# A change to a kernel

A Trainium2 kernel in Tile for eight cores. Each change is traced through the code before it is run; then its result is given, and at the end why.

## The inputs

From the reference program:

~~~python
kernel_name = 'mk_seq_preln_d1_jaxref_r8_0c9815'
~~~

The reference program's inputs, by name, type and shape, before any split over the cores:

~~~text
L0_attn_x: bfloat16 [1, 2048, 256]
L0_attn_Wq: bfloat16 [256, 256]
L0_attn_Wk: bfloat16 [64, 256]
L0_attn_Wv: bfloat16 [64, 256]
L0_attn_Wp: bfloat16 [256, 256]
L0_ffn_gate_w: bfloat16 [16, 256]
L0_ffn_w_gate_up: bfloat16 [16, 256, 352]
L0_ffn_w_down: bfloat16 [16, 176, 256]
L0_ffn_shared_gate_up: bfloat16 [256, 704]
L0_ffn_shared_down: bfloat16 [352, 256]
~~~

## The kernel

This version passes the check below.

~~~python
import numpy as np
import concourse.bass as bass
from concourse import mybir
BF = mybir.dt.bfloat16
F32 = mybir.dt.float32
U32 = mybir.dt.uint32
AF = mybir.ActivationFunctionType
OP = mybir.AluOpType
NC = 8
T = 64
EPS = 1e-5
RATE = [(0, 0), (0, 1), (1, 1), (1, 1)]
def input_shard_spec():
    return {}
def _np_bf16():
    import ml_dtypes
    return ml_dtypes.bfloat16
def _tables():
    half = 8
    inv = 1.0 / 10000.0 ** (np.arange(half) / half)
    tab = np.zeros((NC, 128, 1040), np.float64)
    def rope(tok):
        ang = tok[None, :] * inv[np.arange(16) % 8][:, None]
        return np.cos(ang), np.sin(ang)
    for c in range(NC):
        kt = 256 * c + np.arange(256)
        qt = 8 * np.arange(256) + c
        for o, tok in ((0, kt), (512, qt)):
            cs, sn = rope(tok)
            for h in range(4):
                tab[c, 32 * h : 32 * h + 16, o : o + 256] = cs
                tab[c, 32 * h : 32 * h + 16, o + 256 : o + 512] = sn
        tab[c, :, 1024:1040] = np.arange(128)[:, None] <= (8 * np.arange(16) + c)[None, :]
    return tab.astype(_np_bf16())
def _consts():
    ident = np.eye(128)
    rot = np.zeros((128, 128))
    sel = np.zeros((128, 128))
    for h in range(4):
        for d in range(8):
            rot[32 * h + d + 8, 32 * h + d] = -1.0
            rot[32 * h + d, 32 * h + d + 8] = 1.0
        sel[32 * h + 16, 32 * h : 32 * h + 32] = 1.0
    ones_row = np.zeros((128, 1))
    ones_row[16::32] = 1.0
    iota = np.tile(np.arange(16)[None, :], (128, 1))
    return np.concatenate([ident, rot, sel, ones_row, iota, np.zeros((128, 15))], 1).astype(_np_bf16())
def _units(ci):
    ga, gb = 4 * ci, 4 * ci + 4
    sizes = [(j, 16 * (gb - j)) for j in range(ga, gb)]
    full = [(j, 64) for j in range(ga)]
    units = []
    units.append([sizes[0], sizes[1], sizes[3]])
    rest = [sizes[2]]
    for i in range(0, len(full), 2):
        units.append(full[i : i + 2])
    units.insert(1, rest)
    out = []
    for u in units:
        o, lst = 0, []
        for j, n in u:
            lst.append((j, n, o))
            o += n
        out.append(lst)
    return out
def kernel(tc, ins, outs):
    nc = tc.nc
    x = ins["L0_attn_x"]
    out = outs[0]
    groups = [list(range(NC))]
    tab_d = nc.inline_tensor(_tables(), name="ropetab")
    con_d = nc.inline_tensor(_consts(), name="consts")
    from contextlib import ExitStack
    with ExitStack() as es:
        sb = es.enter_context(tc.sbuf_pool(name="sb", bufs=1))
        wk = es.enter_context(tc.sbuf_pool(name="wk", bufs=2))
        ptp = es.enter_context(tc.sbuf_pool(name="ptp", bufs=3))
        ps_s = es.enter_context(tc.psum_pool(name="ps_s", bufs=2))
        ps_a = es.enter_context(tc.psum_pool(name="ps_a", bufs=1))
        ps_f = es.enter_context(tc.psum_pool(name="ps_f", bufs=2))
        ps_y = es.enter_context(tc.psum_pool(name="ps_y", bufs=1))
        xf = x[0, :, :]
        pid_s = nc.sync.partition_id()
        pid_a = nc.scalar.partition_id()
        x_kv = sb.tile([128, 2, 256], BF, name="x_kv")
        nc.sync.dma_start(
            out=x_kv[:],
            in_=xf.rearrange("(c a p) d -> c p a d", c=8, a=2)[bass.ds(pid_s, 1)].rearrange("c p a d -> (c p) a d"),
        )
        wkp = sb.tile([128, 256], BF, name="wkp")
        nc.vector.memset(wkp[:], 0.0)
        wqp = sb.tile([128, 4, 256], BF, name="wqp")
        nc.vector.memset(wqp[:], 0.0)
        con = sb.tile([128, 416], BF, name="con")
        nc.gpsimd.dma_start(out=con[:], in_=con_d[:, :])
        wv = sb.tile([64, 256], BF, name="wv")
        tab = sb.tile([128, 1040], BF, name="tab")
        nc.scalar.dma_start(out=tab[:], in_=tab_d[bass.ds(pid_a, 1)].rearrange("c p f -> (c p) f"))
        for h in range(4):
            (nc.gpsimd if h % 2 else nc.scalar).dma_start(
                out=wkp[32 * h : 32 * h + 16, :], in_=ins["L0_attn_Wk"][16 * h : 16 * h + 16, :]
            )
        nc.gpsimd.dma_start(out=wv[:], in_=ins["L0_attn_Wv"][:, :])
        x_q = sb.tile([128, 2, 256], BF, name="x_q")
        nc.sync.dma_start(
            out=x_q[:],
            in_=xf.rearrange("(a r c) d -> c r a d", a=2, c=8)[bass.ds(pid_s, 1)].rearrange("c r a d -> (c r) a d"),
        )
        for h in range(4):
            nc.sync.dma_start(
                out=wqp[32 * h : 32 * h + 16, :, :],
                in_=ins["L0_attn_Wq"][64 * h : 64 * h + 64, :].rearrange("(g d) c -> d g c", d=16),
            )
        wp = sb.tile([128, 2, 256], BF, name="wp")
        nc.sync.dma_start(out=wp[:], in_=ins["L0_attn_Wp"].rearrange("(a p) c -> p a c", p=128))
        gw = sb.tile([16, 256], BF, name="gw")
        nc.sync.dma_start(out=gw[:], in_=ins["L0_ffn_gate_w"][:, :])
        xr = sb.tile([128, 4, 256], BF, name="xr")
        for hf in range(2):
            nc.sync.dma_start(
                out=xr[64 * hf : 64 * hf + 64, :, :],
                in_=xf.rearrange("(a r c) d -> c r a d", a=4, c=8)[bass.ds(pid_s, 1)].rearrange(
                    "c r a d -> (c r) a d"
                ),
            )
        ident, irot = con[:, 0:128], con[:, 0:256]
        onesp = con[:, 384:385]
        iota16 = con[:, 385:401]
        mhalf = sb.tile([128, 1], F32, name="mhalf")
        nc.gpsimd.memset(mhalf[:], -0.5)
        pay = sb.tile([128, 400], BF, name="pay")
        nc.gpsimd.memset(pay[:, 256:400], 1.0)
        def layernorm(xin, rows, xn_out):
            st = wk.tile([128, 6], F32, name="st")
            mv = wk.tile([128, 2], F32, name="mv")
            nc.vector.bn_stats(out=st[:rows], in_=xin)
            nc.vector.bn_aggr(out=mv[:rows], in_=st[:rows])
            nc.vector.tensor_scalar(
                out=mv[:rows, 1:2], in0=mv[:rows, 1:2], scalar1=EPS, scalar2=1.0, op0=OP.add, op1=OP.mult
            )
            rs = wk.tile([128, 1], F32, name="rs")
            nc.gpsimd.tensor_tensor(out=rs[:rows], in0=mv[:rows, 1:2], in1=mhalf[:rows], op=OP.pow)
            nc.vector.tensor_scalar(
                out=xn_out, in0=xin, scalar1=mv[:rows, 0:1], scalar2=rs[:rows], op0=OP.subtract, op1=OP.mult
            )
        wkA = sb.tile([128, 2, 256], BF, name="wkA")
        wvT = sb.tile([128, 2, 64], BF, name="wvT")
        pwk = ps_s.tile([128, 2, 512], F32, name="pwk", tag="S")
        for k in range(2):
            nc.tensor.matmul(
                pwk[:, 0, 256 * k : 256 * k + 256],
                lhsT=wkp[:, 128 * k : 128 * k + 128],
                rhs=irot,
                start=True,
                stop=True,
                skip_group_check=True,
            )
        for k in range(2):
            nc.tensor.matmul(
                pwk[:, 1, 64 * k : 64 * k + 64],
                lhsT=wv[:, 128 * k : 128 * k + 128],
                rhs=ident[0:64, 0:64],
                start=True,
                stop=True,
                skip_group_check=True,
            )
        nc.scalar.copy(out=wkA[:].rearrange("p k f -> p (k f)"), in_=pwk[:, 0, :])
        nc.scalar.copy(out=wvT[:].rearrange("p k f -> p (k f)"), in_=pwk[:, 1, 0:128])
        xkn = sb.tile([128, 2, 256], BF, name="xkn")
        for a in range(2):
            layernorm(x_kv[:, a, :], 128, xkn[:, a, :])
        xkT = sb.tile([128, 2, 256], BF, name="xkT")
        px = ps_f.tile([128, 2, 256], BF, name="px", tag="F")
        for a in range(2):
            for k in range(2):
                nc.tensor.transpose(
                    out=px[:, k, 128 * a : 128 * a + 128], in_=xkn[:, a, 128 * k : 128 * k + 128], identity=ident
                )
        nc.scalar.copy(out=xkT[:], in_=px[:])
        pkv = ps_s.tile([128, 2, 512], F32, name="pkv", tag="S")
        for r in range(2):
            for k in range(2):
                nc.tensor.matmul(
                    pkv[:, 0, 256 * r : 256 * r + 256],
                    lhsT=wkA[:, k, 128 * r : 128 * r + 128],
                    rhs=xkT[:, k, :],
                    start=k == 0,
                    stop=k == 1,
                    skip_group_check=True,
                )
        for a in range(2):
            for k in range(2):
                nc.tensor.matmul(
                    pkv[:, 1, 64 * a : 64 * a + 64],
                    lhsT=xkT[:, k, 128 * a : 128 * a + 128],
                    rhs=wvT[:, k, :],
                    start=k == 0,
                    stop=k == 1,
                    skip_group_check=True,
                )
        kc = sb.tile([128, 2, 256], F32, name="kc")
        nc.vector.tensor_tensor(
            out=kc[:].rearrange("p r f -> p (r f)"), in0=pkv[:, 0, :], in1=tab[:, 0:512], op=OP.mult
        )
        nc.vector.scalar_tensor_tensor(
            out=pay[:, 0:256], in0=kc[:, 0, :], scalar=onesp, in1=kc[:, 1, :], op0=OP.add, op1=OP.add
        )
        nc.scalar.copy(
            out=pay[:, 256:392].rearrange("p (a h d) -> p a h d", a=2, h=4)[:, :, :, 0:16],
            in_=pkv[:, 1, 0:128].rearrange("p (a h d) -> p a h d", a=2, h=4),
        )
        every = sb.tile([128, 8, 400], BF, name="every")
        with tc.collective(replica_groups=groups, shared_outs=[every[:]], sems=1) as cc:
            (recv,) = cc.sems
            inc = cc.remote_dma_broadcast_einops(every[:], pay[:], remote_sem=recv, repeat="R p f -> S p R f")
            cc.wait_inc(recv, inc, acquire=[every[:]])
        wqA = sb.tile([128, 2, 4, 256], BF, name="wqA")
        for k in range(2):
            pwq = ps_s.tile([128, 2, 512], F32, name="pwq", tag="S")
            for g in range(4):
                nc.tensor.matmul(
                    pwq[:, g // 2, 256 * (g % 2) : 256 * (g % 2) + 256],
                    lhsT=wqp[:, g, 128 * k : 128 * k + 128],
                    rhs=irot,
                    start=True,
                    stop=True,
                    skip_group_check=True,
                )
            d = wqA[:, k].rearrange("p g f -> p (g f)").rearrange("p (b f) -> p b f", b=2)
            if k == 0:
                nc.scalar.copy(out=d, in_=pwq[:])
            else:
                nc.vector.tensor_copy(out=d, in_=pwq[:])
        xqn = sb.tile([128, 2, 256], BF, name="xqn")
        for a in range(2):
            layernorm(x_q[:, a, :], 128, xqn[:, a, :])
        xqT = sb.tile([128, 2, 256], BF, name="xqT")
        pxq = ps_f.tile([128, 2, 256], BF, name="pxq", tag="F")
        for a in range(2):
            for k in range(2):
                nc.tensor.transpose(
                    out=pxq[:, k, 128 * a : 128 * a + 128], in_=xqn[:, a, 128 * k : 128 * k + 128], identity=ident
                )
        nc.scalar.copy(out=xqT[:], in_=pxq[:])
        qT = sb.tile([128, 4, 256], BF, name="qT")
        for a in range(2):
            asl = slice(128 * a, 128 * a + 128)
            pq = ps_s.tile([128, 2, 512], F32, name="pq", tag="S")
            for r in range(2):
                for g in range(4):
                    for k in range(2):
                        nc.tensor.matmul(
                            pq[:, r, 128 * g : 128 * g + 128],
                            lhsT=wqA[:, k, g, 128 * r : 128 * r + 128],
                            rhs=xqT[:, k, asl],
                            start=k == 0,
                            stop=k == 1,
                            skip_group_check=True,
                        )
            qq = wk.tile([128, 2, 4, 128], F32, name="qq")
            for r in range(2):
                tb = tab[:, 512 + 256 * r + 128 * a : 512 + 256 * r + 128 * a + 128]
                nc.vector.tensor_tensor(
                    out=qq[:, r],
                    in0=pq[:, r, :].rearrange("p (g t) -> p g t", g=4),
                    in1=tb.unsqueeze(1).broadcast_to([128, 4, 128]),
                    op=OP.mult,
                )
            nc.gpsimd.tensor_tensor(out=qT[:, :, asl], in0=qq[:, 0], in1=qq[:, 1], op=OP.add)
        wpp = sb.tile([128, 2, 4, 4, 16], BF, name="wpp")
        for a in range(2):
            nc.gpsimd.tensor_copy(
                out=wpp[:, a].rearrange("p g h d -> p h g d"),
                in_=wp[:, a, :].rearrange("p (h g d) -> p h g d", h=4, g=4),
            )
        pw3 = ps_f.tile([128, 2, 256], BF, name="pw3", tag="F")
        for b in range(2):
            for a in range(2):
                nc.tensor.transpose(
                    out=pw3[:, b, 128 * a : 128 * a + 128],
                    in_=wpp[:, a].rearrange("p g h d -> p (g h d)")[:, 128 * b : 128 * b + 128],
                    identity=ident,
                )
        wpT = sb.tile([128, 2, 256], BF, name="wpT")
        nc.vector.tensor_copy(out=wpT[:], in_=pw3[:])
        pw4 = ps_f.tile([128, 2, 16], BF, name="pw4", tag="F")
        for k in range(2):
            nc.tensor.transpose(out=pw4[:, k, :], in_=gw[:, 128 * k : 128 * k + 128], identity=ident[0:16, 0:16])
        gwT = sb.tile([128, 2, 16], BF, name="gwT")
        nc.vector.tensor_copy(out=gwT[:], in_=pw4[:])
        wgu = sb.tile([128, 2, 16, 352], BF, name="wgu")
        sgu = sb.tile([128, 2, 704], BF, name="sgu")
        wd = sb.tile([128, 2, 13, 256], BF, name="wd")
        tok = every[0:1, 7, 0:1]
        for t in (wgu[0:1, 0, 0, 0:1], sgu[0:1, 0, 0:1], wd[0:1, 0, 0, 0:1]):
            nc.gpsimd.tensor_copy(out=t, in_=tok)
        wgv = ins["L0_ffn_w_gate_up"].rearrange("e (k p) j -> k p e j", k=2)
        for q in range(2):
            for hf in range(2):
                for k in range(2):
                    nc.sync.dma_start(
                        out=wgu[:, k, 8 * hf + 4 * q : 8 * hf + 4 * q + 4, :],
                        in_=wgv[k, :, 8 * hf + 4 * q : 8 * hf + 4 * q + 4, :],
                    )
        nc.sync.dma_start(out=sgu[:], in_=ins["L0_ffn_shared_gate_up"].rearrange("(k p) j -> p k j", k=2))
        wdn = ins["L0_ffn_w_down"].rearrange("e j h -> (e j) h").rearrange("(f s p) h -> p f s h", f=2, p=128)
        sdn = ins["L0_ffn_shared_down"]
        for hf in range(2):
            nc.sync.dma_start(out=wd[:, hf, 0:11, :], in_=wdn[:, hf])
            nc.sync.dma_start(out=wd[:, hf, 11, :], in_=sdn[176 * hf : 176 * hf + 128, :])
            nc.sync.dma_start(out=wd[0:48, hf, 12, :], in_=sdn[176 * hf + 128 : 176 * hf + 176, :])
        mask = tab[:, 1024:1040]
        acc2 = ps_a.tile([128, 2, 4, T], F32, name="acc2")
        nc.vector.memset(acc2[:], 0.0)
        def qk_pair(ci, u, pt, hp):
            q0 = T * ci
            tot = 4 * sum(n for _, n, _ in u)
            s = ps_s.tile([128, 2, 512], F32, name="s", tag="S")
            for j, n, o in u:
                for i in range(2):
                    h = 2 * hp + i
                    hs = slice(32 * h, 32 * h + 32)
                    nc.tensor.matmul(
                        s[:, i, 4 * o : 4 * o + 4 * n].rearrange("p (g n) -> p g n", g=4),
                        lhsT=every[hs, j // 2, 128 * (j % 2) : 128 * (j % 2) + 128],
                        rhs=qT[hs, :, q0 + T - n : q0 + T],
                        start=True,
                        stop=True,
                        skip_group_check=True,
                        tile_position=(32 * h, 0),
                    )
            nc.scalar.activation(
                out=pt[:, 2 * hp : 2 * hp + 2, 0:tot], in_=s[:, :, 0:tot], func=AF.Exp, scale=0.25
            )
            for j, n, o in u:
                if j >= 4 * ci:
                    v = pt[:, 2 * hp : 2 * hp + 2, 4 * o : 4 * o + 4 * n].rearrange("p h (g n) -> p h g n", g=4)
                    v = v[:, :, :, 0:16]
                    nc.gpsimd.tensor_tensor(
                        out=v,
                        in0=v,
                        in1=mask.unsqueeze(1).unsqueeze(1).broadcast_to([128, 2, 4, 16]),
                        op=OP.mult,
                    )
        def av(ci, u, pt, first):
            acc = acc2[:, ci % 2]
            for j, n, o in u:
                vb = 256 + 68 * (j % 2)
                for h in range(4):
                    nc.tensor.matmul(
                        acc[32 * h : 32 * h + 17, :, T - n : T],
                        lhsT=every[:, j // 2, vb + 17 * h : vb + 17 * h + 17],
                        rhs=pt[:, h, 4 * o : 4 * o + 4 * n].rearrange("p (g n) -> p g n", g=4),
                        start=first,
                        stop=False,
                        skip_group_check=True,
                        tile_position=(0, 32 * h),
                    )
                first = False
        def ffn(ci):
            last = ci == 3
            small = nc.vector if last else nc.gpsimd
            accS = wk.tile([128, 4, T], BF, name="accS")
            nc.vector.tensor_copy(out=accS[:], in_=acc2[:, ci % 2])
            yield
            pat = ps_y.tile([64, 4, 128], BF, name="pat", tag="Y")
            for g in range(4):
                nc.tensor.transpose(out=pat[:, g, :], in_=accS[:, g, :], identity=ident)
            pv4 = pat[:].rearrange("p g (h s) -> p g h s", s=32)
            rec = wk.tile([64, 4, 4], F32, name="rec")
            nc.vector.reciprocal(out=rec[:], in_=pv4[:, :, :, 16])
            on = wk.tile([64, 4, 4, 16], BF, name="on")
            nc.vector.tensor_tensor(
                out=on[:],
                in0=pv4[:, :, :, 0:16],
                in1=rec[:].unsqueeze(3).broadcast_to([64, 4, 4, 16]),
                op=OP.mult,
            )
            yield
            pon = ps_y.tile([128, 2, T], BF, name="pon", tag="Y")
            onf = on[:].rearrange("p g h d -> p (g h d)")
            for b in range(2):
                nc.tensor.transpose(out=pon[:, b, :], in_=onf[:, 128 * b : 128 * b + 128], identity=ident[0:64, 0:64])
            oT = wk.tile([128, 2, T], BF, name="oT")
            nc.vector.tensor_copy(out=oT[:], in_=pon[:])
            yield
            pp = ps_y.tile([128, 256], F32, name="pp", tag="Y")
            for b in range(2):
                for hf in range(2):
                    nc.tensor.matmul(
                        pp[64 * hf : 64 * hf + 64, :],
                        lhsT=oT[:, b, :],
                        rhs=wpT[:, b, :],
                        start=b == 0,
                        stop=b == 1,
                        skip_group_check=True,
                        tile_position=(0, 64 * hf),
                    )
            x2 = wk.tile([128, 256], F32, name="x2")
            nc.vector.tensor_tensor(out=x2[:], in0=pp[:], in1=xr[:, ci, :], op=OP.add)
            xn = wk.tile([128, 256], BF, name="xn")
            layernorm(x2[:], 128, xn[:])
            yield
            px2 = ps_y.tile([128, 2, 128], BF, name="px2", tag="Y")
            for k in range(2):
                nc.tensor.transpose(out=px2[:, k, :], in_=xn[:, 128 * k : 128 * k + 128], identity=ident)
            xnT = wk.tile([128, 2, 128], BF, name="xnT")
            nc.vector.tensor_copy(out=xnT[:], in_=px2[:])
            yield
            cs = wk.tile([128, 9], F32, name="cs")
            hh = wk.tile([128, 9, 176], BF, name="hh")
            hf2 = hh[:].rearrange("p e j -> p (e j)")
            hT = wk.tile([128, 13, 128], BF, name="hT")
            def gateup(i, dst):
                for k in range(2):
                    for hf in range(2):
                        if i < 8:
                            rhs = wgu[:, k, 8 * hf + i, :]
                        else:
                            rhs = sgu[:, k, :].rearrange("p (u f j) -> p u f j", u=2, f=2)[:, :, hf, :]
                        nc.tensor.matmul(
                            dst[64 * hf : 64 * hf + 64, :],
                            lhsT=xnT[:, k, 64 * hf : 64 * hf + 64],
                            rhs=rhs,
                            start=k == 0,
                            stop=k == 1,
                            skip_group_check=True,
                            tile_position=(0, 64 * hf),
                        )
            def tanh(i0, c, src):
                th = wk.tile([128, 2, 176], BF, name="th", tag="th")
                nc.scalar.activation(out=th[:, 0:c], in_=src[:, 0:c, 0:176], func=AF.Tanh, scale=0.5)
                return th
            def hmul(i0, c, src, th):
                a1 = wk.tile([128, 2, 176], BF, name="a1", tag="a1")
                nc.vector.scalar_tensor_tensor(
                    out=a1[:, 0:c], in0=th[:, 0:c], scalar=1.0, in1=src[:, 0:c, 0:176], op0=OP.add, op1=OP.mult
                )
                for i in range(c):
                    nc.vector.scalar_tensor_tensor(
                        out=hh[:, i0 + i, :],
                        in0=a1[:, i],
                        scalar=cs[:, i0 + i : i0 + i + 1],
                        in1=src[:, i, 176:352],
                        op0=OP.mult,
                        op1=OP.mult,
                    )
            def hidT(s0, s1):
                ptt = ps_y.tile([128, 5, 128], BF, name="ptt", tag="Y")
                for s in range(s0, s1):
                    w = min(128, 1584 - 128 * s)
                    nc.tensor.transpose(out=ptt[0:w, s - s0, :], in_=hf2[:, 128 * s : 128 * s + w], identity=ident)
                if s1 == 13:
                    nc.vector.tensor_copy(out=hT[:, s0:12, :], in_=ptt[:, 0 : 12 - s0, :])
                    nc.vector.tensor_copy(out=hT[0:48, 12, :], in_=ptt[0:48, 12 - s0, :])
                else:
                    nc.vector.tensor_copy(out=hT[:, s0:s1, :], in_=ptt[:, 0 : s1 - s0, :])
            def router():
                plg = ps_y.tile([128, 16], F32, name="plg", tag="Y")
                for k in range(2):
                    nc.tensor.matmul(plg[:], lhsT=xnT[:, k, :], rhs=gwT[:, k, :], start=k == 0, stop=k == 1)
                lg = wk.tile([128, 16], F32, name="lg")
                nc.vector.tensor_copy(out=lg[:], in_=plg[:])
                mx = wk.tile([128, 8], F32, name="mx")
                mi = wk.tile([128, 8], U32, name="mi")
                nc.vector.max(out=mx[:], in_=lg[:])
                nc.vector.max_index(out=mi[:], in_max=mx[:], in_values=lg[:])
                nm = wk.tile([128, 1], F32, name="nm")
                small.tensor_scalar(out=nm[:], in0=mx[:, 0:1], scalar1=-1.0, scalar2=None, op0=OP.mult)
                ex = wk.tile([128, 16], F32, name="ex")
                sm = wk.tile([128, 1], F32, name="sm")
                nc.scalar.activation(out=ex[:], in_=lg[:], func=AF.Exp, bias=nm[:], accum_out=sm[:])
                mf = wk.tile([128, 2], F32, name="mf")
                small.tensor_copy(out=mf[:], in_=mi[:, 0:2])
                oh = wk.tile([128, 16], F32, name="oh")
                nc.vector.tensor_scalar(out=oh[:], in0=iota16, scalar1=mf[:, 0:1], scalar2=None, op0=OP.is_equal)
                oh2 = wk.tile([128, 16], F32, name="oh2")
                nc.vector.scalar_tensor_tensor(
                    out=oh2[:], in0=iota16, scalar=mf[:, 1:2], in1=oh[:], op0=OP.is_equal, op1=OP.add
                )
                rs2 = wk.tile([128, 1], F32, name="rs2")
                nc.vector.reciprocal(out=rs2[:], in_=sm[:])
                ex2 = wk.tile([128, 16], F32, name="ex2")
                small.tensor_scalar(
                    out=ex2[:], in0=ex[:], scalar1=rs2[:], scalar2=0.5, op0=OP.mult, op1=OP.mult
                )
                nc.gpsimd.memset(cs[:, 8:9], 0.5)
                for hf in range(2):
                    ps = slice(64 * hf, 64 * hf + 64)
                    small.tensor_tensor(
                        out=cs[ps, 0:8],
                        in0=ex2[ps, 8 * hf : 8 * hf + 8],
                        in1=oh2[ps, 8 * hf : 8 * hf + 8],
                        op=OP.mult,
                    )
            if last:
                batches = [(0, 1), (1, 2), (3, 2), (5, 2), (7, 2)]
            else:
                batches = [(i, 1) for i in range(9)]
            prev = None
            tdone = 0
            for bi, (i0, c) in enumerate(batches):
                if last:
                    pg = ps_s.tile([128, 2, 512], F32, name="pg", tag="S")
                else:
                    pg = ps_f.tile([128, 1, 512], F32, name="pg", tag="F")
                for i in range(c):
                    gateup(i0 + i, pg[:, i, 0:352])
                if bi == 0:
                    router()
                if prev is not None:
                    hmul(*prev)
                    have = 176 * prev[0]
                    if have >= 512 * (tdone + 1):
                        hidT(4 * tdone, 4 * tdone + 4)
                        tdone += 1
                th = tanh(i0, c, pg)
                prev = (i0, c, pg, th)
                yield
            hmul(*prev)
            while tdone < 2:
                hidT(4 * tdone, 4 * tdone + 4)
                tdone += 1
            yield
            hidT(8, 13)
            yield
            y = ps_y.tile([128, 256], F32, name="y", tag="Y")
            for s in range(13):
                w = min(128, 1584 - 128 * s)
                for hf in range(2):
                    nc.tensor.matmul(
                        y[64 * hf : 64 * hf + 64, :],
                        lhsT=hT[0:w, s, 64 * hf : 64 * hf + 64],
                        rhs=wd[0:w, hf, s, :],
                        start=s == 0,
                        stop=s == 12,
                        skip_group_check=True,
                        tile_position=(0, 64 * hf),
                    )
            f1 = wk.tile([64, 256], F32, name="f1")
            nc.vector.tensor_tensor(out=f1[:], in0=y[0:64], in1=x2[0:64], op=OP.add)
            fin = wk.tile([64, 256], BF, name="fin")
            nc.vector.tensor_tensor(out=fin[:], in0=f1[:], in1=y[64:128], op=OP.add)
            rc = sb.tile([64, 8, 256], BF, name="rc%d" % ci)
            with tc.collective(replica_groups=groups, shared_outs=[rc[:]], sems=1) as cc:
                (rv,) = cc.sems
                inc = cc.remote_dma_broadcast_einops(rc[:], fin[:], remote_sem=rv, repeat="R p f -> S p R f")
                cc.wait_inc(rv, inc, acquire=[rc[:]])
            r0 = 512 * ci
            nc.sync.dma_start(
                out=out[0, r0 : r0 + 512, :].rearrange("(r c) e -> r c e", c=8),
                in_=rc[:],
            )
        with tc.manual_schedule(
            engines={mybir.EngineType.PE, mybir.EngineType.Activation, mybir.EngineType.DVE}
        ):
            pend = []
            def fill(n):
                while n and pend:
                    try:
                        next(pend[0])
                        n -= 1
                    except StopIteration:
                        pend.pop(0)
            prev = None
            for ci in range(4):
                for ui, u in enumerate(_units(ci)):
                    pt = ptp.tile([128, 4, 512], BF, name="pt")
                    qk_pair(ci, u, pt, 0)
                    fill(RATE[ci][0])
                    qk_pair(ci, u, pt, 1)
                    if prev is not None:
                        av(*prev)
                        if prev[0] != ci:
                            pend.append(ffn(prev[0]))
                            fill(1)
                    fill(RATE[ci][1])
                    prev = (ci, u, pt, ui == 0)
            av(*prev)
            pend.append(ffn(3))
            fill(1000)
~~~

## The check

Each version is built for the chip and then run in the instruction-level simulator with its race detector on. The run must end, and the outputs must be finite and agree with the reference within bounds. A version can fail by a data race, a semaphore race, a deadlock, NaN or inf, wrong values, a read of memory that it has not written, or a refusal by the build. The simulator fills memory that was never written with NaN and refuses most reads of bytes that still belong to an earlier tile. Tile gives a tile its slot at its first write; tiles of one tag take their slots in the order in which the code first writes them, while other ready work may be reordered; a deadlock over slots is found when the kernel is built. The race detector takes semaphore waits and drains, with what follows from them, as order. Queue order serves between TensorE's matmuls and transposes, except in the row-tile case below; on another engine it does not order a compute instruction's write after an earlier compute instruction's read, whatever the distance. It also counts as data races, when nothing orders them, two engines on one PSUM bank and 32-partition quadrant, reads included; two matmuls from different row tiles of one tiling mode into one bank and quadrant; and two Pool instructions in which different Q7 cores both read or both write the same 16 partitions, the cores being counted from each operand's start partition. A wait on an engine's compute instruction covers its earlier compute instructions. Most reads of SBUF or PSUM bytes last written under another tensor's name are refused, padding included.

## Change 1, to the kernel above

~~~diff
--- before.py
+++ after.py
@@ -79,42 +79,46 @@
         ps_a = es.enter_context(tc.psum_pool(name="ps_a", bufs=1))
         ps_f = es.enter_context(tc.psum_pool(name="ps_f", bufs=2))
         ps_y = es.enter_context(tc.psum_pool(name="ps_y", bufs=1))
+        es.enter_context(tc.manual_schedule())
         xf = x[0, :, :]
+        wkp = sb.tile([128, 256], BF, name="wkp")
+        nc.vector.memset(wkp[:], 0.0)
+        wqp = sb.tile([128, 4, 256], BF, name="wqp")
+        nc.vector.memset(wqp[:], 0.0)
+        mhalf = sb.tile([128, 2], F32, name="mhalf")
+        nc.gpsimd.memset(mhalf[:], -0.5)
+        pay = sb.tile([128, 400], BF, name="pay")
+        nc.gpsimd.memset(pay[:, 256:400], 1.0)
+        con = sb.tile([128, 416], BF, name="con")
+        nc.scalar.dma_start(out=con[:], in_=con_d[:, :])
+        nc.scalar.dma_start(
+            out=wkp[:].rearrange("(h s) c -> h s c", s=32)[:, 0:16, :],
+            in_=ins["L0_attn_Wk"].rearrange("(h d) c -> h d c", d=16),
+        )
         pid_s = nc.sync.partition_id()
-        pid_a = nc.scalar.partition_id()
         x_kv = sb.tile([128, 2, 256], BF, name="x_kv")
         nc.sync.dma_start(
             out=x_kv[:],
             in_=xf.rearrange("(c a p) d -> c p a d", c=8, a=2)[bass.ds(pid_s, 1)].rearrange("c p a d -> (c p) a d"),
         )
-        wkp = sb.tile([128, 256], BF, name="wkp")
-        nc.vector.memset(wkp[:], 0.0)
-        wqp = sb.tile([128, 4, 256], BF, name="wqp")
-        nc.vector.memset(wqp[:], 0.0)
-        con = sb.tile([128, 416], BF, name="con")
-        nc.gpsimd.dma_start(out=con[:], in_=con_d[:, :])
         wv = sb.tile([64, 256], BF, name="wv")
+        nc.scalar.dma_start(out=wv[:], in_=ins["L0_attn_Wv"][:, :])
+        for h in range(4):
+            (nc.scalar if h < 2 else nc.sync).dma_start(
+                out=wqp[32 * h : 32 * h + 16, :, :],
+                in_=ins["L0_attn_Wq"][64 * h : 64 * h + 64, :].rearrange("(g d) c -> d g c", d=16),
+            )
         tab = sb.tile([128, 1040], BF, name="tab")
-        nc.scalar.dma_start(out=tab[:], in_=tab_d[bass.ds(pid_a, 1)].rearrange("c p f -> (c p) f"))
-        for h in range(4):
-            (nc.gpsimd if h % 2 else nc.scalar).dma_start(
-                out=wkp[32 * h : 32 * h + 16, :], in_=ins["L0_attn_Wk"][16 * h : 16 * h + 16, :]
-            )
-        nc.gpsimd.dma_start(out=wv[:], in_=ins["L0_attn_Wv"][:, :])
+        nc.sync.dma_start(out=tab[:], in_=tab_d[bass.ds(pid_s, 1)].rearrange("c p f -> (c p) f"))
         x_q = sb.tile([128, 2, 256], BF, name="x_q")
         nc.sync.dma_start(
             out=x_q[:],
             in_=xf.rearrange("(a r c) d -> c r a d", a=2, c=8)[bass.ds(pid_s, 1)].rearrange("c r a d -> (c r) a d"),
         )
-        for h in range(4):
-            nc.sync.dma_start(
-                out=wqp[32 * h : 32 * h + 16, :, :],
-                in_=ins["L0_attn_Wq"][64 * h : 64 * h + 64, :].rearrange("(g d) c -> d g c", d=16),
-            )
         wp = sb.tile([128, 2, 256], BF, name="wp")
-        nc.sync.dma_start(out=wp[:], in_=ins["L0_attn_Wp"].rearrange("(a p) c -> p a c", p=128))
+        nc.scalar.dma_start(out=wp[:], in_=ins["L0_attn_Wp"].rearrange("(a p) c -> p a c", p=128))
         gw = sb.tile([16, 256], BF, name="gw")
-        nc.sync.dma_start(out=gw[:], in_=ins["L0_ffn_gate_w"][:, :])
+        nc.scalar.dma_start(out=gw[:], in_=ins["L0_ffn_gate_w"][:, :])
         xr = sb.tile([128, 4, 256], BF, name="xr")
         for hf in range(2):
             nc.sync.dma_start(
@@ -126,22 +130,27 @@
         ident, irot = con[:, 0:128], con[:, 0:256]
         onesp = con[:, 384:385]
         iota16 = con[:, 385:401]
-        mhalf = sb.tile([128, 1], F32, name="mhalf")
-        nc.gpsimd.memset(mhalf[:], -0.5)
-        pay = sb.tile([128, 400], BF, name="pay")
-        nc.gpsimd.memset(pay[:, 256:400], 1.0)
-        def layernorm(xin, rows, xn_out):
-            st = wk.tile([128, 6], F32, name="st")
-            mv = wk.tile([128, 2], F32, name="mv")
-            nc.vector.bn_stats(out=st[:rows], in_=xin)
-            nc.vector.bn_aggr(out=mv[:rows], in_=st[:rows])
+        identF = sb.tile([128, 128], F32, name="identF")
+        nc.gpsimd.tensor_copy(out=identF[:], in_=ident)
+        mask = tab[:, 1024:1040]
+        acc2 = ps_a.tile([128, 2, 4, T], F32, name="acc2")
+        nc.vector.memset(acc2[:], 0.0)
+        def ln_stats(xin, n):
+            mv = wk.tile([128, n, 2], F32, name="mv", tag="mv%d" % n)
+            st = wk.tile([128, n, 6], F32, name="st", tag="st%d" % n)
+            for i in range(n):
+                nc.vector.bn_stats(out=st[:, i, :], in_=xin(i))
+            for i in range(n):
+                nc.vector.bn_aggr(out=mv[:, i, :], in_=st[:, i, :])
+            rs = wk.tile([128, n], F32, name="rs", tag="rs%d" % n)
             nc.vector.tensor_scalar(
-                out=mv[:rows, 1:2], in0=mv[:rows, 1:2], scalar1=EPS, scalar2=1.0, op0=OP.add, op1=OP.mult
-            )
-            rs = wk.tile([128, 1], F32, name="rs")
-            nc.gpsimd.tensor_tensor(out=rs[:rows], in0=mv[:rows, 1:2], in1=mhalf[:rows], op=OP.pow)
+                out=rs[:], in0=mv[:, :, 1], scalar1=EPS, scalar2=1.0, op0=OP.add, op1=OP.mult
+            )
+            nc.gpsimd.tensor_tensor(out=rs[:], in0=rs[:], in1=mhalf[:, 0:n], op=OP.pow)
+            return mv, rs
+        def ln_apply(xin, mv, rs, i, o):
             nc.vector.tensor_scalar(
-                out=xn_out, in0=xin, scalar1=mv[:rows, 0:1], scalar2=rs[:rows], op0=OP.subtract, op1=OP.mult
+                out=o, in0=xin, scalar1=mv[:, i, 0:1], scalar2=rs[:, i : i + 1], op0=OP.subtract, op1=OP.mult
             )
         wkA = sb.tile([128, 2, 256], BF, name="wkA")
         wvT = sb.tile([128, 2, 64], BF, name="wvT")
@@ -166,54 +175,6 @@
             )
         nc.scalar.copy(out=wkA[:].rearrange("p k f -> p (k f)"), in_=pwk[:, 0, :])
         nc.scalar.copy(out=wvT[:].rearrange("p k f -> p (k f)"), in_=pwk[:, 1, 0:128])
-        xkn = sb.tile([128, 2, 256], BF, name="xkn")
-        for a in range(2):
-            layernorm(x_kv[:, a, :], 128, xkn[:, a, :])
-        xkT = sb.tile([128, 2, 256], BF, name="xkT")
-        px = ps_f.tile([128, 2, 256], BF, name="px", tag="F")
-        for a in range(2):
-            for k in range(2):
-                nc.tensor.transpose(
-                    out=px[:, k, 128 * a : 128 * a + 128], in_=xkn[:, a, 128 * k : 128 * k + 128], identity=ident
-                )
-        nc.scalar.copy(out=xkT[:], in_=px[:])
-        pkv = ps_s.tile([128, 2, 512], F32, name="pkv", tag="S")
-        for r in range(2):
-            for k in range(2):
-                nc.tensor.matmul(
-                    pkv[:, 0, 256 * r : 256 * r + 256],
-                    lhsT=wkA[:, k, 128 * r : 128 * r + 128],
-                    rhs=xkT[:, k, :],
-                    start=k == 0,
-                    stop=k == 1,
-                    skip_group_check=True,
-                )
-        for a in range(2):
-            for k in range(2):
-                nc.tensor.matmul(
-                    pkv[:, 1, 64 * a : 64 * a + 64],
-                    lhsT=xkT[:, k, 128 * a : 128 * a + 128],
-                    rhs=wvT[:, k, :],
-                    start=k == 0,
-                    stop=k == 1,
-                    skip_group_check=True,
-                )
-        kc = sb.tile([128, 2, 256], F32, name="kc")
-        nc.vector.tensor_tensor(
-            out=kc[:].rearrange("p r f -> p (r f)"), in0=pkv[:, 0, :], in1=tab[:, 0:512], op=OP.mult
-        )
-        nc.vector.scalar_tensor_tensor(
-            out=pay[:, 0:256], in0=kc[:, 0, :], scalar=onesp, in1=kc[:, 1, :], op0=OP.add, op1=OP.add
-        )
-        nc.scalar.copy(
-            out=pay[:, 256:392].rearrange("p (a h d) -> p a h d", a=2, h=4)[:, :, :, 0:16],
-            in_=pkv[:, 1, 0:128].rearrange("p (a h d) -> p a h d", a=2, h=4),
-        )
-        every = sb.tile([128, 8, 400], BF, name="every")
-        with tc.collective(replica_groups=groups, shared_outs=[every[:]], sems=1) as cc:
-            (recv,) = cc.sems
-            inc = cc.remote_dma_broadcast_einops(every[:], pay[:], remote_sem=recv, repeat="R p f -> S p R f")
-            cc.wait_inc(recv, inc, acquire=[every[:]])
         wqA = sb.tile([128, 2, 4, 256], BF, name="wqA")
         for k in range(2):
             pwq = ps_s.tile([128, 2, 512], F32, name="pwq", tag="S")
@@ -227,13 +188,60 @@
                     skip_group_check=True,
                 )
             d = wqA[:, k].rearrange("p g f -> p (g f)").rearrange("p (b f) -> p b f", b=2)
-            if k == 0:
-                nc.scalar.copy(out=d, in_=pwq[:])
-            else:
-                nc.vector.tensor_copy(out=d, in_=pwq[:])
+            nc.scalar.copy(out=d, in_=pwq[:])
+        kmv, krs = ln_stats(lambda i: x_kv[:, i, :], 2)
+        xkn = sb.tile([128, 2, 256], BF, name="xkn")
+        for a in range(2):
+            ln_apply(x_kv[:, a, :], kmv, krs, a, xkn[:, a, :])
+        xkT = sb.tile([128, 2, 256], BF, name="xkT")
+        px = ps_f.tile([128, 2, 256], BF, name="px", tag="F")
+        for a in range(2):
+            for k in range(2):
+                nc.tensor.transpose(
+                    out=px[:, k, 128 * a : 128 * a + 128], in_=xkn[:, a, 128 * k : 128 * k + 128], identity=ident
+                )
+        nc.vector.tensor_copy(out=xkT[:], in_=px[:])
+        qmv, qrs = ln_stats(lambda i: x_q[:, i, :], 2)
+        pkv = ps_s.tile([128, 2, 512], F32, name="pkv", tag="S")
+        for a in range(2):
+            for k in range(2):
+                nc.tensor.matmul(
+                    pkv[:, 1, 64 * a : 64 * a + 64],
+                    lhsT=xkT[:, k, 128 * a : 128 * a + 128],
+                    rhs=wvT[:, k, :],
+                    start=k == 0,
+                    stop=k == 1,
+                    skip_group_check=True,
+                )
+        for r in range(2):
+            for k in range(2):
+                nc.tensor.matmul(
+                    pkv[:, 0, 256 * r : 256 * r + 256],
+                    lhsT=wkA[:, k, 128 * r : 128 * r + 128],
+                    rhs=xkT[:, k, :],
+                    start=k == 0,
+                    stop=k == 1,
+                    skip_group_check=True,
+                )
+        nc.scalar.copy(
+            out=pay[:, 256:392].rearrange("p (a h d) -> p a h d", a=2, h=4)[:, :, :, 0:16],
+            in_=pkv[:, 1, 0:128].rearrange("p (a h d) -> p a h d", a=2, h=4),
+        )
+        kc = sb.tile([128, 2, 256], F32, name="kc")
+        nc.vector.tensor_tensor(
+            out=kc[:].rearrange("p r f -> p (r f)"), in0=pkv[:, 0, :], in1=tab[:, 0:512], op=OP.mult
+        )
+        nc.vector.scalar_tensor_tensor(
+            out=pay[:, 0:256], in0=kc[:, 0, :], scalar=onesp, in1=kc[:, 1, :], op0=OP.add, op1=OP.add
+        )
+        every = sb.tile([128, 8, 400], BF, name="every")
+        with tc.collective(replica_groups=groups, shared_outs=[every[:]], sems=1) as cc:
+            (recv,) = cc.sems
+            inc = cc.remote_dma_broadcast_einops(every[:], pay[:], remote_sem=recv, repeat="R p f -> S p R f")
+            cc.wait_inc(recv, inc, acquire=[every[:]])
         xqn = sb.tile([128, 2, 256], BF, name="xqn")
         for a in range(2):
-            layernorm(x_q[:, a, :], 128, xqn[:, a, :])
+            ln_apply(x_q[:, a, :], qmv, qrs, a, xqn[:, a, :])
         xqT = sb.tile([128, 2, 256], BF, name="xqT")
         pxq = ps_f.tile([128, 2, 256], BF, name="pxq", tag="F")
         for a in range(2):
@@ -243,58 +251,65 @@
                 )
         nc.scalar.copy(out=xqT[:], in_=pxq[:])
         qT = sb.tile([128, 4, 256], BF, name="qT")
-        for a in range(2):
+        def q_half(a):
             asl = slice(128 * a, 128 * a + 128)
-            pq = ps_s.tile([128, 2, 512], F32, name="pq", tag="S")
+            qq = wk.tile([128, 2, 4, 128], F32, name="qq")
             for r in range(2):
+                pq = ps_f.tile([128, 4, 128], F32, name="pq", tag="F")
                 for g in range(4):
                     for k in range(2):
                         nc.tensor.matmul(
-                            pq[:, r, 128 * g : 128 * g + 128],
+                            pq[:, g, :],
                             lhsT=wqA[:, k, g, 128 * r : 128 * r + 128],
                             rhs=xqT[:, k, asl],
                             start=k == 0,
                             stop=k == 1,
                             skip_group_check=True,
                         )
-            qq = wk.tile([128, 2, 4, 128], F32, name="qq")
-            for r in range(2):
                 tb = tab[:, 512 + 256 * r + 128 * a : 512 + 256 * r + 128 * a + 128]
                 nc.vector.tensor_tensor(
-                    out=qq[:, r],
-                    in0=pq[:, r, :].rearrange("p (g t) -> p g t", g=4),
-                    in1=tb.unsqueeze(1).broadcast_to([128, 4, 128]),
-                    op=OP.mult,
-                )
-            nc.gpsimd.tensor_tensor(out=qT[:, :, asl], in0=qq[:, 0], in1=qq[:, 1], op=OP.add)
+                    out=qq[:, r], in0=pq[:], in1=tb.unsqueeze(1).broadcast_to([128, 4, 128]), op=OP.mult
+                )
+            (nc.gpsimd if a else nc.vector).tensor_tensor(
+                out=qT[:, :, asl], in0=qq[:, 0], in1=qq[:, 1], op=OP.add
+            )
+        q_half(0)
         wpp = sb.tile([128, 2, 4, 4, 16], BF, name="wpp")
+        wpT = sb.tile([128, 2, 256], BF, name="wpT")
+        gwT = sb.tile([128, 2, 16], BF, name="gwT")
         for a in range(2):
             nc.gpsimd.tensor_copy(
                 out=wpp[:, a].rearrange("p g h d -> p h g d"),
                 in_=wp[:, a, :].rearrange("p (h g d) -> p h g d", h=4, g=4),
             )
-        pw3 = ps_f.tile([128, 2, 256], BF, name="pw3", tag="F")
-        for b in range(2):
-            for a in range(2):
+        def other_weights():
+            pw3 = ps_f.tile([128, 2, 256], BF, name="pw3", tag="F")
+            for b in range(2):
+                for a in range(2):
+                    nc.tensor.transpose(
+                        out=pw3[:, b, 128 * a : 128 * a + 128],
+                        in_=wpp[:, a].rearrange("p g h d -> p (g h d)")[:, 128 * b : 128 * b + 128],
+                        identity=ident,
+                    )
+            nc.vector.tensor_copy(out=wpT[:], in_=pw3[:])
+            pw4 = ps_f.tile([128, 2, 16], BF, name="pw4", tag="F")
+            for k in range(2):
                 nc.tensor.transpose(
-                    out=pw3[:, b, 128 * a : 128 * a + 128],
-                    in_=wpp[:, a].rearrange("p g h d -> p (g h d)")[:, 128 * b : 128 * b + 128],
-                    identity=ident,
-                )
-        wpT = sb.tile([128, 2, 256], BF, name="wpT")
-        nc.vector.tensor_copy(out=wpT[:], in_=pw3[:])
-        pw4 = ps_f.tile([128, 2, 16], BF, name="pw4", tag="F")
-        for k in range(2):
-            nc.tensor.transpose(out=pw4[:, k, :], in_=gw[:, 128 * k : 128 * k + 128], identity=ident[0:16, 0:16])
-        gwT = sb.tile([128, 2, 16], BF, name="gwT")
-        nc.vector.tensor_copy(out=gwT[:], in_=pw4[:])
+                    out=pw4[:, k, :], in_=gw[:, 128 * k : 128 * k + 128], identity=ident[0:16, 0:16]
+                )
+            nc.vector.tensor_copy(out=gwT[:], in_=pw4[:])
         wgu = sb.tile([128, 2, 16, 352], BF, name="wgu")
         sgu = sb.tile([128, 2, 704], BF, name="sgu")
         wd = sb.tile([128, 2, 13, 256], BF, name="wd")
-        tok = every[0:1, 7, 0:1]
-        for t in (wgu[0:1, 0, 0, 0:1], sgu[0:1, 0, 0:1], wd[0:1, 0, 0, 0:1]):
-            nc.gpsimd.tensor_copy(out=t, in_=tok)
         wgv = ins["L0_ffn_w_gate_up"].rearrange("e (k p) j -> k p e j", k=2)
+        tok = every[0:1, 7, 0:8]
+        nc.gpsimd.tensor_copy(
+            out=wgu[0:1, :, 0:16:4, 0], in_=tok.rearrange("p (k e) -> p k e", k=2)
+        )
+        nc.gpsimd.tensor_copy(out=sgu[0:1, 0, 0:1], in_=tok[:, 0:1])
+        nc.gpsimd.tensor_copy(
+            out=wd[0:1, :, 10:13, 0], in_=tok[:, 0:6].rearrange("p (k e) -> p k e", k=2)
+        )
         for q in range(2):
             for hf in range(2):
                 for k in range(2):
@@ -309,9 +324,6 @@
             nc.sync.dma_start(out=wd[:, hf, 0:11, :], in_=wdn[:, hf])
             nc.sync.dma_start(out=wd[:, hf, 11, :], in_=sdn[176 * hf : 176 * hf + 128, :])
             nc.sync.dma_start(out=wd[0:48, hf, 12, :], in_=sdn[176 * hf + 128 : 176 * hf + 176, :])
-        mask = tab[:, 1024:1040]
-        acc2 = ps_a.tile([128, 2, 4, T], F32, name="acc2")
-        nc.vector.memset(acc2[:], 0.0)
         def qk_pair(ci, u, pt, hp):
             q0 = T * ci
             tot = 4 * sum(n for _, n, _ in u)
@@ -336,7 +348,7 @@
                 if j >= 4 * ci:
                     v = pt[:, 2 * hp : 2 * hp + 2, 4 * o : 4 * o + 4 * n].rearrange("p h (g n) -> p h g n", g=4)
                     v = v[:, :, :, 0:16]
-                    nc.gpsimd.tensor_tensor(
+                    (nc.gpsimd if ci else nc.vector).tensor_tensor(
                         out=v,
                         in0=v,
                         in1=mask.unsqueeze(1).unsqueeze(1).broadcast_to([128, 2, 4, 16]),
@@ -360,12 +372,12 @@
         def ffn(ci):
             last = ci == 3
             small = nc.vector if last else nc.gpsimd
-            accS = wk.tile([128, 4, T], BF, name="accS")
+            accS = wk.tile([128, 4, T], F32, name="accS")
             nc.vector.tensor_copy(out=accS[:], in_=acc2[:, ci % 2])
             yield
-            pat = ps_y.tile([64, 4, 128], BF, name="pat", tag="Y")
+            pat = ps_y.tile([64, 4, 128], F32, name="pat", tag="Y")
             for g in range(4):
-                nc.tensor.transpose(out=pat[:, g, :], in_=accS[:, g, :], identity=ident)
+                nc.tensor.transpose(out=pat[:, g, :], in_=accS[:, g, :], identity=identF[:])
             pv4 = pat[:].rearrange("p g (h s) -> p g h s", s=32)
             rec = wk.tile([64, 4, 4], F32, name="rec")
             nc.vector.reciprocal(out=rec[:], in_=pv4[:, :, :, 16])
@@ -399,7 +411,8 @@
             x2 = wk.tile([128, 256], F32, name="x2")
             nc.vector.tensor_tensor(out=x2[:], in0=pp[:], in1=xr[:, ci, :], op=OP.add)
             xn = wk.tile([128, 256], BF, name="xn")
-            layernorm(x2[:], 128, xn[:])
+            mv, rs = ln_stats(lambda i: x2[:], 1)
+            ln_apply(x2[:], mv, rs, 0, xn[:])
             yield
             px2 = ps_y.tile([128, 2, 128], BF, name="px2", tag="Y")
             for k in range(2):
@@ -551,31 +564,32 @@
                 out=out[0, r0 : r0 + 512, :].rearrange("(r c) e -> r c e", c=8),
                 in_=rc[:],
             )
-        with tc.manual_schedule(
-            engines={mybir.EngineType.PE, mybir.EngineType.Activation, mybir.EngineType.DVE}
-        ):
-            pend = []
-            def fill(n):
-                while n and pend:
-                    try:
-                        next(pend[0])
-                        n -= 1
-                    except StopIteration:
-                        pend.pop(0)
-            prev = None
-            for ci in range(4):
-                for ui, u in enumerate(_units(ci)):
-                    pt = ptp.tile([128, 4, 512], BF, name="pt")
-                    qk_pair(ci, u, pt, 0)
-                    fill(RATE[ci][0])
-                    qk_pair(ci, u, pt, 1)
-                    if prev is not None:
-                        av(*prev)
-                        if prev[0] != ci:
-                            pend.append(ffn(prev[0]))
-                            fill(1)
-                    fill(RATE[ci][1])
-                    prev = (ci, u, pt, ui == 0)
-            av(*prev)
-            pend.append(ffn(3))
-            fill(1000)
+        pend = []
+        def fill(n):
+            while n and pend:
+                try:
+                    next(pend[0])
+                    n -= 1
+                except StopIteration:
+                    pend.pop(0)
+        prev = None
+        for ci in range(4):
+            for ui, u in enumerate(_units(ci)):
+                pt = ptp.tile([128, 4, 512], BF, name="pt")
+                qk_pair(ci, u, pt, 0)
+                fill(RATE[ci][0])
+                qk_pair(ci, u, pt, 1)
+                if (ci, ui) == (0, 0):
+                    q_half(1)
+                if (ci, ui) == (0, 1):
+                    other_weights()
+                if prev is not None:
+                    av(*prev)
+                    if prev[0] != ci:
+                        pend.append(ffn(prev[0]))
+                        fill(1)
+                fill(RATE[ci][1])
+                prev = (ci, u, pt, ui == 0)
+        av(*prev)
+        pend.append(ffn(3))
+        fill(1000)
~~~

### Trace

1. Hunks in order.
   - `manual_schedule()` now covers every engine for the whole body.
   - Input DMAs move between queues. The four `wkp` DMAs become one with `wkp[:].rearrange("(h s) c -> h s c", s=32)[:, 0:16, :]`. `mhalf` widens to two columns, and `tab` uses `pid_s`.
   - `identF` is new, the `acc2` memset moves up, and `layernorm` splits into `ln_stats` and `ln_apply` (tags `mv1/mv2`, `st1/st2`, `rs1/rs2`).
   - `wqA` comes before K, both copies on ScalarE. The V matmuls precede K.
   - `pq` moves from tag S to tag F, one bank per `r`. `q_half(1)` and `other_weights()` are deferred into the loop.
   - The token copies cover more elements. The ci=0 masks move to VectorE.
   - `accS` and `pat` become F32 and use `identF`. The loop leaves its own schedule block.

2. Does a fixed order on all engines close a cycle at the start? VectorE issues both weight memsets first. ScalarE then issues `con`, and the `wkp` DMA, which waits for its memset. SP issues `x_kv`, two `wqp` DMAs (after the memset), `tab`, `x_q` and `xr`. None of these needs a later instruction of its own queue.

3. Is the merged `wkp` DMA well addressed? Source [4,16,256] matches destination [4,16,256]. By flat indexing the rows are 32h+d, d<16, the same bytes as the removed loop, over the memset's bytes and under the same name. The later dim, however, steps one partition. The Trainium skill, DMA: Bandwidth & Descriptors, warns that on silicon the DGE takes the partition from dim 0 only, so such a form builds, runs and mis-addresses. Taken literally, row d would run 512·d bytes onward in partition 32h, over neighbouring tiles. The check is run in the simulator, and no printed line shows whether it applies the flat pattern or the silicon's reading. This stays open as the main risk.

4. PSUM space. S is 2×2 banks, `acc2` is 2·4·64·4 = 2048 bytes or one bank, F is two and Y is one: eight. `pq` [128,4,128] F32 is 2048 bytes, one bank. `pat` [64,4,128] F32 is also exactly 2048 bytes.

5. S slots under the fixed order: `pwk` 0, `pwq` 1, `pwq` 0, `pkv` 1, then the `s` tiles. The second `pwq` waits for the two ScalarE copies of `pwk`, which precede the `wqA` copies on ScalarE. `pkv` waits for the first `wqA` copy. Both readers of `pkv` follow its matmuls. No cycle.

6. F slots: `px`, `pxq`, two `pq`, two more `pq` in `q_half(1)`, `pw3`, `pw4`, then `pg`. Each `pq` is freed by its own VectorE multiply, next in VectorE order. Could `other_weights` meet a held `pg`? It is called at (0,1), while the first `ffn` is appended only when `prev[0] != ci`, at ci=1. No `pg` exists yet.

7. `q_half(1)` on TensorE follows both `qk_pair` calls of unit (0,0). VectorE has first the ci=0 masks, which wait for the exponentials, and those wait only for earlier matmuls. Its `qT[:, :, 128:256]` write is first read at ci=2, where q0=128. Units 0 and 1 read columns 0 to 127, written by `q_half(0)` on VectorE. No unwritten column is read.

8. `ln_stats`, n=2: `st` gets i=0 and i=1, `mv` both pairs, `rs` [128,2] from `mv[:, :, 1]`, and Pool raises it to `mhalf[:, 0:2]`, both columns set. K and Q use tag `mv2` with two buffers, so Q's statistics do not overwrite K's. In `ffn`, n=1 uses `mhalf[:, 0:1]`. Every operand starts at partition 0, so Q7 cores keep their own partitions.

9. V before K in `pkv`: V goes to bank 1, K to bank 0. ScalarE reads bank 1 and VectorE bank 0, so the readers do not collide. Within bank 1, a=0 finishes k=0,1 before a=1 starts. The PSUM page of the Trainium skill says `first_mm` clears bits and leaves data, so closed columns survive.

10. Tokens: `0:16:4` gives e=0,4,8,12 for k=0,1: eight elements, one in each of the eight `wgu` DMAs' ranges. `10:13` in both halves gives one element in each of the six `wd` DMAs. `tok` is `every[0:1, 7, 0:8]`, written by the collective. Shapes [1,2,4] and [1,2,3] match. The SP weight loads wait on Pool after the collective. SP then issues only the output stores.

11. Pool's compute order: memsets, `identF` after `con`, the two powers, `wpp`, tokens, the `q_half(1)` add, masks from ci=1, `ffn` work. What the collective needs is the `pay` writes, on ScalarE and VectorE, whose inputs come from earlier Pool powers. Later `ffn` collectives send `fin`, and no core's send depends on another core's later send.

12. FP32 transposes: `accS`, `identF` and `pat` are all F32. `acc2` rows 17 to 31 of each quadrant are zero from the memset, so no NaN enters. `rec` reads slot 16, the ones column. The mask on VectorE takes two SBUF inputs starting at partition 0, in place, after ScalarE's write.

13. Slots, reads and orders close by their own lines. The riskiest new access is the partition-splitting `wkp` destination: by its access pattern it names the rows of the removed loop, after the memset, while silicon addressing would give wrong K weights or overwrite neighbours. With no printed line putting that addressing in the simulator, a narrow pass is the forecast.

Verdict before the run: it passes the check (chance of passing: 57 in 100).

### Result

The version read memory that it had not written, or went out of bounds.

~~~text
concourse.bass_interp.WorkerFailure: Worker process crashed during simulation: 1 (exit code 1), 2 (exit code 1), 3 (exit code 1), 5 (exit code 1), 6 (exit code 1), 8 (exit code 1)
Worker 1 raised ValueError: wkp_117: access pattern [[8192, 4], [1, 4096]] at element offset 0, with 2-byte elements, spans bytes [0, 8192) of each partition, counted from the tensor's first byte there, but the tensor's bytes there are [0, 512). On trn2 a run past the end does not wrap into the next partition: it lands on whatever is allocated after the tensor in the same one. Keep the access inside the tensor, or allocate one tensor that covers the whole range
(The other workers' errors are in this exception's `raised`, and on stderr.)
~~~

## Trying a fix

Step 3 found this fault and left it open. The message settles it: `wkp_117` has pattern [[8192, 4], [1, 4096]], so each of four partitions would take 4096 elements, 8192 bytes, against a 512-byte row. Each head's sixteen rows need a DMA with partitions in dim 0.

~~~diff
--- before.py
+++ after.py
@@ -92,8 +92,8 @@
         con = sb.tile([128, 416], BF, name="con")
         nc.scalar.dma_start(out=con[:], in_=con_d[:, :])
-        nc.scalar.dma_start(
-            out=wkp[:].rearrange("(h s) c -> h s c", s=32)[:, 0:16, :],
-            in_=ins["L0_attn_Wk"].rearrange("(h d) c -> h d c", d=16),
-        )
+        for h in range(4):
+            nc.scalar.dma_start(
+                out=wkp[32 * h : 32 * h + 16, :], in_=ins["L0_attn_Wk"][16 * h : 16 * h + 16, :]
+            )
         pid_s = nc.sync.partition_id()
         x_kv = sb.tile([128, 2, 256], BF, name="x_kv")
~~~

Each destination is now sixteen consecutive partitions of 256 elements, inside its own 512-byte row, and the four DMAs fill the same rows after the memset. They stay on the ScalarE queue and take no new space. The first fault stopped the run early, so a race among Pool instructions in the now fixed order, such as the `cs` memset beside the half-partition products, may still show. A pass is more likely than not. Chance of passing: 70 in 100.

The patched version passed the check.

The run confirms that four loads with the rows on dim 0 end the refusal and that nothing it hid fails the check; the patched version was not run on a chip. The patch cures the fault. It gives up only the merge into one DMA: all four loads stay on ScalarE's queue, and the other hunks stand, though no run tested any of them alone.

## Why change 1 failed

The deciding rule is that an SBUF operand of a DMA takes its partitions from dim 0 alone, and later dims step inside the partition's row. The Trainium skill, DMA: Bandwidth & Descriptors, states it, and the message applies it: it counts the second dim's 4096 elements inside each partition. In the first kernel the loop over `wkp[32 * h : 32 * h + 16, :]` kept the rows on dim 0.

On trn2 itself the merged load would go wrong without a refusal. That page reports such patterns, measured on trn2, as building, running and writing unrelated SBUF bytes.

The trace in hindsight. Step 3 found the place and the mechanism, including the correct offset: "row d would run 512·d bytes onward in partition 32h". It then left this open because "no printed line shows whether it applies the flat pattern or the silicon's reading". Step 13 turned that open question into a narrow pass.

The forecast allowed that the simulator might honour flat indexing. Row 1 would already start just past the tensor's row, so under the rule that the step cited the access leaves the tensor. The check's list of failures does not name such an access; the result line and the message do.

The counts in steps 4 and 10 hold: eight PSUM banks, eight `wgu` tokens and six `wd` tokens. Step 11 is incomplete where it puts the `pay` writes "on ScalarE and VectorE": the ones columns come from Pool's `nc.gpsimd.memset(pay[:, 256:400], 1.0)`. That memset stands early in Pool's order, so the step's conclusion is not changed.

To carry over. When several DMAs into an SBUF tile are merged by splitting its partition axis, take the partitions from dim 0 alone and compare the remaining dims' span in bytes with the tile's row. A longer span leaves the tensor.
